# Re-cutting the three scatter lists that build the early count matrix, with matching pool pacing and duplicate-search widths

A Trainium2 kernel in raw Bass, reviewed for correctness before it was run.

## The reference

~~~python
import numpy as np
import jax
import jax.numpy as jnp
def _softmax(x, axis=-1):
    return jax.nn.softmax(x, axis=axis)
def _gelu(x):
    return jax.nn.gelu(x, approximate=True)
def _silu(x):
    return jax.nn.silu(x)
def _sigmoid(x):
    return jax.nn.sigmoid(x)
def _layernorm(x, axis=-1, eps=1e-05):
    m = jnp.mean(x, axis=axis, keepdims=True)
    v = jnp.var(x, axis=axis, keepdims=True)
    return (x - m) / jnp.sqrt(v + eps)
def _scatter_add(tgt, idx, src, axis=0):
    return tgt.at[idx].add(src)
def _segment_sum(src, seg, n):
    return jax.ops.segment_sum(src, seg, n)
kernel_name = 'mk_gnn_resnorm_d4_gnn_r16_d1076e'
def setup_inputs(seed: int=0):
    np.random.seed(seed)
    _w = jnp.asarray
    def _rec_inputs():
        import jax
        import jax.numpy as jnp
        _gk = jax.random.key(seed)
        x = -0.0003713 + 1 * jax.random.normal(jax.random.fold_in(_gk, 1), (6250, 128), jnp.float32)
        _s = jax.random.randint(jax.random.fold_in(_gk, 2), (50000,), 0, 6250, jnp.int32)
        _d = jax.random.randint(jax.random.fold_in(_gk, 3), (50000,), 0, 6250, jnp.int32)
        _loop = jnp.arange(6250, dtype=jnp.int32)
        src = jnp.concatenate([_s, _d, _loop])
        dst = jnp.concatenate([_d, _s, _loop])
        _o = jnp.argsort(dst, stable=True)
        src = src[_o]
        dst = dst[_o]
        edge_weight = jax.random.uniform(jax.random.fold_in(_gk, 12), (106250,), jnp.float32, 0.0, 0.999998)
        return (x, src, dst, edge_weight)
    x, src, dst, edge_weight = _rec_inputs()
    def _L0_gnn_setup():
        import jax, jax.numpy as jnp
        import numpy as np
        N = 6250
        E = 100000
        D_IN = 128
        D_HID = 128
        D_OUT = 128
        def _sage_conv(h, src, dst, Wl, bl, Wr):
            msgs = h[src]
            agg = jax.ops.segment_sum(msgs, dst, num_segments=N)
            deg = jax.ops.segment_sum(jnp.ones((src.shape[0],), h.dtype), dst, num_segments=N)
            agg = agg / jnp.maximum(deg, 1.0)[:, None]
            return agg @ Wl.T + bl + h @ Wr.T
        key = jax.random.key(seed)
        ks = jax.random.split(key, 8)
        x = jax.random.normal(ks[0], (N, D_IN), dtype=jnp.float32)
        edge_index = jax.random.randint(ks[1], (2, E), 0, N, dtype=jnp.int64)
        s = 0.02
        W1l = jax.random.normal(ks[2], (D_HID, D_IN), dtype=jnp.float32) * s
        b1l = jnp.zeros((D_HID,), dtype=jnp.float32)
        W1r = jax.random.normal(ks[3], (D_HID, D_IN), dtype=jnp.float32) * s
        W2l = jax.random.normal(ks[4], (D_OUT, D_HID), dtype=jnp.float32) * s
        b2l = jnp.zeros((D_OUT,), dtype=jnp.float32)
        W2r = jax.random.normal(ks[5], (D_OUT, D_HID), dtype=jnp.float32) * s
        return {'x': x, 'edge_index': edge_index, 'W1l': W1l, 'b1l': b1l, 'W1r': W1r, 'W2l': W2l, 'b2l': b2l, 'W2r': W2r}
    _L0_gnn_all = _L0_gnn_setup()
    _L0_gnn_in = {k: v for k, v in _L0_gnn_all.items() if k in ('W1l', 'b1l', 'W1r', 'W2l', 'b2l', 'W2r')}
    del _L0_gnn_all
    def _L1_gnn_setup():
        import jax, jax.numpy as jnp
        import numpy as np
        N_NODES = 6250
        N_EDGES = 100000
        IN_DIM, HID_DIM, OUT_DIM = (128, 64, 128)
        def gcn_conv(x, edge_index, W, b):
            n = x.shape[0]
            loop = jnp.arange(n, dtype=edge_index.dtype)
            src = jnp.concatenate([edge_index[0], loop])
            dst = jnp.concatenate([edge_index[1], loop])
            deg = jax.ops.segment_sum(jnp.ones_like(dst, dtype=x.dtype), dst, num_segments=n)
            dinv = jnp.where(deg > 0, jax.lax.rsqrt(deg), 0.0)
            norm = dinv[src] * dinv[dst]
            h = x @ W
            msg = h[src] * norm[:, None]
            agg = jax.ops.segment_sum(msg, dst, num_segments=n)
            return agg + b
        key = jax.random.key(seed)
        k1, k2, k3, k4 = jax.random.split(key, 4)
        x = jax.random.normal(k1, (N_NODES, IN_DIM), dtype=jnp.float32)
        edge_index = jax.random.randint(k2, (2, N_EDGES), 0, N_NODES, dtype=jnp.int32)
        W_conv = jax.random.normal(k3, (IN_DIM, HID_DIM), dtype=jnp.float32) * (1.0 / np.sqrt(IN_DIM))
        b_conv = jnp.zeros((HID_DIM,), dtype=jnp.float32)
        W_lin = jax.random.normal(k4, (HID_DIM, OUT_DIM), dtype=jnp.float32) * (1.0 / np.sqrt(HID_DIM))
        b_lin = jnp.zeros((OUT_DIM,), dtype=jnp.float32)
        return {'x': x, 'edge_index': edge_index, 'W_conv': W_conv, 'b_conv': b_conv, 'W_lin': W_lin, 'b_lin': b_lin}
    _L1_gnn_all = _L1_gnn_setup()
    _L1_gnn_in = {k: v for k, v in _L1_gnn_all.items() if k in ('W_conv', 'b_conv', 'W_lin', 'b_lin')}
    del _L1_gnn_all
    def _L2_gnn_setup():
        import jax, jax.numpy as jnp
        import numpy as np
        N_NODES = 6250
        def gcn_conv(x, edge_index, W, b):
            n = x.shape[0]
            h = x @ W
            loop = jnp.arange(n, dtype=edge_index.dtype)
            src = jnp.concatenate([edge_index[0], loop])
            dst = jnp.concatenate([edge_index[1], loop])
            deg = jax.ops.segment_sum(jnp.ones_like(dst, dtype=h.dtype), dst, num_segments=n)
            dinv = jnp.where(deg > 0, jax.lax.rsqrt(deg), 0.0)
            norm = dinv[src] * dinv[dst]
            msg = h[src] * norm[:, None]
            out = jax.ops.segment_sum(msg, dst, num_segments=n)
            return out + b
        key = jax.random.key(seed)
        k1, k2, k3, k4 = jax.random.split(key, 4)
        nfeat = nhid = 128
        x = jax.random.normal(k1, (N_NODES, nfeat), dtype=jnp.float32)
        edge_index = jax.random.randint(k2, (2, 40000), 0, N_NODES, dtype=jnp.int64)
        s = 1.0 / np.sqrt(nfeat)
        W1 = jax.random.normal(k3, (nfeat, nhid), dtype=jnp.float32) * s
        W2 = jax.random.normal(k4, (nhid, nhid), dtype=jnp.float32) * s
        b1 = jnp.zeros((nhid,), dtype=jnp.float32)
        b2 = jnp.zeros((nhid,), dtype=jnp.float32)
        return {'x': x, 'edge_index': edge_index, 'W1': W1, 'b1': b1, 'W2': W2, 'b2': b2}
    _L2_gnn_all = _L2_gnn_setup()
    _L2_gnn_in = {k: v for k, v in _L2_gnn_all.items() if k in ('W1', 'b1', 'W2', 'b2')}
    del _L2_gnn_all
    def _L3_gnn_setup():
        import jax, jax.numpy as jnp
        import numpy as np
        LN_EPS = 1e-05
        K = 3
        NUM_LAYERS = 3
        key = jax.random.key(seed)
        ks = jax.random.split(key, 6)
        N, E, D = (3125, 40000, 128)
        node = jax.random.normal(ks[0], (N, D), dtype=jnp.float32)
        edge_index = jax.random.randint(ks[1], (2, E), 0, N, dtype=jnp.int32)
        edge_attr = jax.random.uniform(ks[2], (E,), dtype=jnp.float32)
        batch_ptr = jnp.sort(jax.random.randint(ks[3], (11,), 0, N, dtype=jnp.int32))
        W = jax.random.normal(ks[4], (NUM_LAYERS, K + 1, D, D), dtype=jnp.float32) / np.sqrt(D)
        bias = jnp.zeros((NUM_LAYERS, D), dtype=jnp.float32)
        gamma = jnp.ones((NUM_LAYERS, D), dtype=jnp.float32)
        beta = jnp.zeros((NUM_LAYERS, D), dtype=jnp.float32)
        return {'node': node, 'edge_index': edge_index, 'edge_attr': edge_attr, 'batch_ptr': batch_ptr, 'W': W, 'bias': bias, 'gamma': gamma, 'beta': beta}
    _L3_gnn_all = _L3_gnn_setup()
    _L3_gnn_in = {k: v for k, v in _L3_gnn_all.items() if k in ('batch_ptr', 'W', 'bias', 'gamma', 'beta')}
    del _L3_gnn_all
    return {'x': x, 'src': src, 'dst': dst, 'edge_weight': edge_weight, 'L0_gnn_W1l': _L0_gnn_in['W1l'], 'L0_gnn_b1l': _L0_gnn_in['b1l'], 'L0_gnn_W1r': _L0_gnn_in['W1r'], 'L0_gnn_W2l': _L0_gnn_in['W2l'], 'L0_gnn_b2l': _L0_gnn_in['b2l'], 'L0_gnn_W2r': _L0_gnn_in['W2r'], 'L1_gnn_W_conv': _L1_gnn_in['W_conv'], 'L1_gnn_b_conv': _L1_gnn_in['b_conv'], 'L1_gnn_W_lin': _L1_gnn_in['W_lin'], 'L1_gnn_b_lin': _L1_gnn_in['b_lin'], 'L2_gnn_W1': _L2_gnn_in['W1'], 'L2_gnn_b1': _L2_gnn_in['b1'], 'L2_gnn_W2': _L2_gnn_in['W2'], 'L2_gnn_b2': _L2_gnn_in['b2'], 'L3_gnn_batch_ptr': _L3_gnn_in['batch_ptr'], 'L3_gnn_W': _L3_gnn_in['W'], 'L3_gnn_bias': _L3_gnn_in['bias'], 'L3_gnn_gamma': _L3_gnn_in['gamma'], 'L3_gnn_beta': _L3_gnn_in['beta']}
def reference(x, src, dst, edge_weight, L0_gnn_W1l, L0_gnn_b1l, L0_gnn_W1r, L0_gnn_W2l, L0_gnn_b2l, L0_gnn_W2r, L1_gnn_W_conv, L1_gnn_b_conv, L1_gnn_W_lin, L1_gnn_b_lin, L2_gnn_W1, L2_gnn_b1, L2_gnn_W2, L2_gnn_b2, L3_gnn_batch_ptr, L3_gnn_W, L3_gnn_bias, L3_gnn_gamma, L3_gnn_beta):
    import jax
    import jax.numpy as jnp
    def _L0_gnn_ref(x, edge_index, W1l, b1l, W1r, W2l, b2l, W2r):
        import jax, jax.numpy as jnp
        import numpy as np
        N = 6250
        E = 100000
        D_IN = 128
        D_HID = 128
        D_OUT = 128
        def _sage_conv(h, src, dst, Wl, bl, Wr):
            msgs = h[src]
            agg = jax.ops.segment_sum(msgs, dst, num_segments=N)
            deg = jax.ops.segment_sum(jnp.ones((src.shape[0],), h.dtype), dst, num_segments=N)
            agg = agg / jnp.maximum(deg, 1.0)[:, None]
            return agg @ Wl.T + bl + h @ Wr.T
        src, dst = (edge_index[0], edge_index[1])
        h = jax.nn.relu(_sage_conv(x, src, dst, W1l, b1l, W1r))
        return _sage_conv(h, src, dst, W2l, b2l, W2r)
    def _L1_gnn_ref(x, edge_index, W_conv, b_conv, W_lin, b_lin):
        import jax, jax.numpy as jnp
        import numpy as np
        N_NODES = 6250
        N_EDGES = 100000
        IN_DIM, HID_DIM, OUT_DIM = (128, 64, 128)
        def gcn_conv(x, edge_index, W, b):
            n = x.shape[0]
            loop = jnp.arange(n, dtype=edge_index.dtype)
            src = jnp.concatenate([edge_index[0], loop])
            dst = jnp.concatenate([edge_index[1], loop])
            deg = jax.ops.segment_sum(jnp.ones_like(dst, dtype=x.dtype), dst, num_segments=n)
            dinv = jnp.where(deg > 0, jax.lax.rsqrt(deg), 0.0)
            norm = dinv[src] * dinv[dst]
            h = x @ W
            msg = h[src] * norm[:, None]
            agg = jax.ops.segment_sum(msg, dst, num_segments=n)
            return agg + b
        h = gcn_conv(x, edge_index, W_conv, b_conv)
        h = jax.nn.relu(h)
        return h @ W_lin + b_lin
    def _L2_gnn_ref(x, edge_index, W1, b1, W2, b2):
        import jax, jax.numpy as jnp
        import numpy as np
        N_NODES = 6250
        def gcn_conv(x, edge_index, W, b):
            n = x.shape[0]
            h = x @ W
            loop = jnp.arange(n, dtype=edge_index.dtype)
            src = jnp.concatenate([edge_index[0], loop])
            dst = jnp.concatenate([edge_index[1], loop])
            deg = jax.ops.segment_sum(jnp.ones_like(dst, dtype=h.dtype), dst, num_segments=n)
            dinv = jnp.where(deg > 0, jax.lax.rsqrt(deg), 0.0)
            norm = dinv[src] * dinv[dst]
            msg = h[src] * norm[:, None]
            out = jax.ops.segment_sum(msg, dst, num_segments=n)
            return out + b
        h = jax.nn.relu(gcn_conv(x, edge_index, W1, b1))
        out = gcn_conv(h, edge_index, W2, b2)
        return out
    def _L3_gnn_ref(node, edge_index, edge_attr, batch_ptr, W, bias, gamma, beta):
        import jax, jax.numpy as jnp
        import numpy as np
        LN_EPS = 1e-05
        K = 3
        NUM_LAYERS = 3
        N = node.shape[0]
        src, dst = (edge_index[0], edge_index[1])
        deg = jax.ops.segment_sum(edge_attr, dst, num_segments=N)
        dinv = jnp.where(deg > 0, jax.lax.rsqrt(jnp.where(deg > 0, deg, 1.0)), 0.0)
        w = dinv[src] * edge_attr * dinv[dst]
        h = node
        for l in range(NUM_LAYERS):
            out = h @ W[l, 0]
            x = h
            for k in range(1, K + 1):
                x = jax.ops.segment_sum(w[:, None] * x[src], dst, num_segments=N)
                out = out + x @ W[l, k]
            out = out + bias[l]
            y = h + out
            mu = jnp.mean(y, axis=-1, keepdims=True)
            var = jnp.mean(jnp.square(y - mu), axis=-1, keepdims=True)
            y = (y - mu) * jax.lax.rsqrt(var + LN_EPS) * gamma[l] + beta[l]
            h = jax.nn.relu(y)
        return h
    edge_index = jnp.stack([src, dst])
    x = _layernorm(x + _L0_gnn_ref(x, edge_index, L0_gnn_W1l, L0_gnn_b1l, L0_gnn_W1r, L0_gnn_W2l, L0_gnn_b2l, L0_gnn_W2r), axis=-1)
    x = _layernorm(x + _L1_gnn_ref(x, edge_index, L1_gnn_W_conv, L1_gnn_b_conv, L1_gnn_W_lin, L1_gnn_b_lin), axis=-1)
    x = _layernorm(x + _L2_gnn_ref(x, edge_index, L2_gnn_W1, L2_gnn_b1, L2_gnn_W2, L2_gnn_b2), axis=-1)
    x = _layernorm(x + _L3_gnn_ref(x, edge_index, edge_weight, L3_gnn_batch_ptr, L3_gnn_W, L3_gnn_bias, L3_gnn_gamma, L3_gnn_beta), axis=-1)
    return x
_drawn_inputs = setup_inputs
def setup_inputs(seed=0):
    import zlib
    import numpy as np
    out = dict(_drawn_inputs(seed))
    spreads = {'L0_gnn_b1l': (0.0, 0.335),
     'L0_gnn_b2l': (0.0, 0.1),
     'L1_gnn_b_conv': (0.0, 0.1),
     'L1_gnn_b_lin': (0.0, 0.1),
     'L2_gnn_b1': (0.0, 0.1),
     'L2_gnn_b2': (0.0, 0.1),
     'L3_gnn_bias': (0.0, 0.1),
     'L3_gnn_gamma': (1.0, 0.2),
     'L3_gnn_beta': (0.0, 0.1)}
    factors = {'L0_gnn_W1l': 6.652}
    for name, (base, spread) in spreads.items():
        noise = np.random.default_rng([zlib.crc32(name.encode()), seed]).standard_normal(out[name].shape)
        drawn = base * np.exp(spread * noise) if base else spread * noise
        out[name] = jnp.asarray(drawn.astype(out[name].dtype))
    for name, factor in factors.items():
        out[name] = (out[name] * factor).astype(out[name].dtype)
    return out
~~~

## The kernel before

This version passed the check below.

Parts that the change does not touch are left out, as marked.

~~~python
import concourse.bass as bass
from concourse import mybir
from contextlib import ExitStack
import itertools
F32 = mybir.dt.float32
I32 = mybir.dt.int32
BF16 = mybir.dt.bfloat16
ALU = mybir.AluOpType
ACT = mybir.ActivationFunctionType
P = 128
N, D, E = 6250, 128, 106250
D1 = 64
TILES = -(-N // P)
LAST = N - (TILES - 1) * P
CHUNKS = 832
STEPS = CHUNKS + TILES - 1
CG = 7
FULL = E // P
REST = E - FULL * P
NQ = 16
AHEAD = 32
RING = 64
SUB = 8
BATCH = 4
BODY = 16
GT = 7
GROUPS = TILES // GT
PAD_DST = 1 << 20
EPS = 1e-5
HOPS = 3
LAYERS = 3
LINKS = 16
STAGES = 5
assert RING >= AHEAD + 32 and RING >= NQ + TILES - 1 and STEPS % BODY == 0
assert CHUNKS % RING == 0 and TILES % GT == 0
CHP = 36
STP = CHP
MIX = 16
BIAS = 16
RB = 3
HOTS = 27
HB = 3
WIN = 64
LOWS = [min(max((15 * c - 56) >> 1, 0), 2 * P - WIN) for c in range(CHP)]
LEAD, TRAIL = 6, 8
GAP = 4
FAR = 8
QUOTA = [32, 154, 72, 142, 132]
SLOTS = 6
UNIT = 4
ZQ = 2
NEAR = 40
WIDE = 680
WALK = 15
STG = 14
FH = 5
assert STP % HB == 0 and HOTS % HB == 0 and 2 * MIX + 4 == CHP
KINDS = [0, 1, 2, 3, 4] + ["hop1", "hop2", "hop3"] * LAYERS
class Split:
    def __init__(self, sparse, dense, lead=LEAD, trail=TRAIL, gap=GAP, last=GAP):
        self.sparse, self.dense, self.lead, self.trail = sparse, dense, lead, trail
        self.ns = sum(sparse)
        assert self.ns + sum(dense) == TILES and not any(w % 2 for w in sparse)
        self.starts = [sum(dense[:k]) for k in range(len(dense) + 1)]
        self.pairs = self.ns // 2
        self.batches = self.pairs * STP // HB
        self.mm = sum(dense) * TILES
        self.beats = self.mm // 11
        order = [(-(-sum(dense[:k + 1]) * TILES * self.beats // self.mm) - 1, 0, self.ns + self.starts[k], w, k)
                 for k, w in enumerate(dense)]
        order += [(self.beat_of(sum(sparse[:q + 1]) // 2 * STP // HB - 1), 1, sum(sparse[:q]), w, q)
                  for q, w in enumerate(sparse)]
        self.order = sorted(order)
        self.ng = len(order)
        self.rank = {(o[1], o[4]): r for r, o in enumerate(self.order)}
        self.turns = [self.order[0][0] + 1]
        for o in self.order[1:-1]:
            self.turns.append(max(o[0] + 1, self.turns[-1] + gap))
        self.turns.append(max(self.order[-1][0] + 1, self.turns[-1] + last))
        self.zeros = 7 * (len(dense) - 1) + -(-TILES // (28 if dense[-1] == 1 else 7))
        self.zeros_short = 4 * len(dense)
    def place_of(self, m):
        k = sum(self.starts[i] * TILES <= m for i in range(1, len(self.dense)))
        return k, m - self.starts[k] * TILES
    def beat_of(self, batch):
        return self.lead + batch * (self.beats - self.lead - self.trail) // self.batches
    def batches_by(self, beat):
        return sum(self.beat_of(i) <= beat for i in range(self.batches))
    def moved_on(self, r):
        return min(self.batches_by(self.turns[r] + 1), self.batches) + FH
    def group(self, pair):
        q = 0
        while sum(self.sparse[:q + 1]) <= 2 * pair:
            q += 1
        return q
PARTS = 3
FIRST = Split([4, 4], [4] * 9 + [3, 2], 108, -6)
EARLY = Split([4, 4], [4] * 9 + [3, 2], 12, 8)
LATE = Split([4, 4, 4, 4, 2], [4] * 7 + [3], 9, -2, last=2)
SECOND = Split([4, 4], [4] * 9 + [3, 2], 12, 8, FAR, FAR)
SPLITS = [FIRST, SECOND] + [EARLY] * 3 + [LATE] * 9
CUTS = [0, 3, 7, len(EARLY.dense)]
NC = len(CUTS) - 1
AHEAD_OF_ROWS = 60
class Lanes:
    def __init__(self, chunk0, chunk1, lo, hi):
        self.edge0, self.lane, self.lo, self.hi = chunk0 * P, chunk1 - chunk0, lo, hi
        self.width = NEAR + self.lane + NEAR + 1
        assert NEAR < self.lane <= self.edge0
LISTS = [Lanes(chunk0, chunk1, (EARLY.ns + 4 * CUTS[i]) * P, min((EARLY.ns + 4 * CUTS[i + 1]) * P, N))
         for i, (chunk0, chunk1) in enumerate(((132, 347), (334, 619), (607, CHUNKS)))]
LISTS.append(Lanes(300, CHUNKS, LATE.ns * P, N))
LOADS = 6 * (NC - 1) + 10 + 2 * NC
MORE_LOADS = 15
FROM = [SPLITS[max(a - 1, 0)] for a in range(STG)]
GROUP0 = [sum(p.ng for p in SPLITS[:a]) for a in range(STG + 1)]
BATCH0 = [sum(p.batches for p in SPLITS[:a]) for a in range(STG + 1)]
PAIR0 = [sum(p.pairs for p in SPLITS[:a]) for a in range(STG + 1)]
BEAT0 = [sum(p.beats for p in SPLITS[:a]) for a in range(STG + 1)]
UNIT0 = [sum(len(SPLITS[i].dense) * FROM[i].ng for i in range(a)) for a in range(STG + 1)]
DENSE = [(a, k) for a in range(STG) for k in range(len(SPLITS[a].dense))]
SPARSE = [(a, q) for a in range(STG) for q in range(len(SPLITS[a].sparse))]
DENSE_AT = {g: i for i, g in enumerate(DENSE)}
SPARSE_AT = {g: i for i, g in enumerate(SPARSE)}
MOST = max(p.pairs for p in SPLITS)
NS = TILES - 1
RBLOCKS = -(-((TILES + 1) // 2) // RB)
WBLOCKS = -(-MOST // RB)
WINDOW = 40
PAIRS = (TILES + 1) // 2
EDGES = E + 66 * P
BOUNDS = [(max(0, 17 * P * n - 1500) // (P * P), min((17 * P * n + 1500) // (P * P), CG - 1)) for n in range(1, TILES)]
SPAN = CHP - WALK
WB = SPAN // HB
assert SPAN % HB == 0 and HOTS * WIN <= (SPAN - 7) * P and SPAN >= MIX + 3 and SPAN >= BODY
AHEAD_UNITS = 6
AHEAD_OF_FLAG = 100
HOLD = 16
WALK_HELD, SWEEP_HELD, LAST_HELD = 160, 432, 544
SHIFTS = 8
def pace(a, c):
    p = SPLITS[a]
    m = p.beat_of(c // HB) * p.mm // p.beats
    k, m = p.place_of(min(m, p.mm - 1))
    ends = itertools.accumulate(o[3] * p.dense[k] for o in FROM[a].order)
    return k * FROM[a].ng + sum(e <= m for e in ends) - AHEAD_UNITS
def turning(beat):
    return [(a, r) for a in range(STG) if 0 <= beat - BEAT0[a] < 2 * SPLITS[a].beats
            for r in range(SPLITS[a].ng) if BEAT0[a] + SPLITS[a].turns[r] == beat]
def unit_turn(a, k, u):
    return UNIT0[a] + k * FROM[a].ng + u
def ln_turn(a, r):
    return sum(SPLITS[i].ng for i in (1, 2, 4, 7, 10) if i < a) + (r * 2 if a == STG - 1 else r)
def xo_turn(a, r):
    return sum(SPLITS[i].ng for i in (0, 1, 2, 3, 4, 7, 10) if i < a) + r
def turns_back(kind):
    return kind not in (3, 4, "hop3")
def turn_no(a, r):
    return sum(SPLITS[i].ng for i in range(a) if turns_back(KINDS[i])) + r
ROWS = ["L0_gnn_b1l", "L0_gnn_b2l", "L1_gnn_b_lin", "L2_gnn_b1", "L2_gnn_b2"]
SQUARE = ["L0_gnn_W1l", "L0_gnn_W1r", "L0_gnn_W2l", "L0_gnn_W2r"]
def program(nc, A, out):
    ctx = ExitStack()
    with ctx:
        def sb(name, shape, dt=F32):
            return ctx.enter_context(nc.sbuf_tensor(name, shape, dt))
        def pb(name, shape):
            return ctx.enter_context(nc.psum_tensor(name, shape, F32))
        def sem(name):
            return ctx.enter_context(nc.semaphore(name))
        tables = [nc.dram_tensor(f"table{i}", (TILES * P, D), F32, kind="Internal").ap() for i in range(2)]
        table = tables[0]
        dst_pad = nc.dram_tensor("dst_pad", (CG * P, P), F32, kind="Internal").ap()
        wgt_pad = nc.dram_tensor("wgt_pad", (CG * P, P), F32, kind="Internal").ap()
        src_pad = nc.dram_tensor("src_pad", (CG * P, P), F32, kind="Internal").ap()
        e_dst, e_src = (nc.dram_tensor(n, (EDGES,), I32, kind="Internal").ap() for n in ("e_dst", "e_src"))
        e_wgt = nc.dram_tensor("e_wgt", (EDGES,), F32, kind="Internal").ap()
        counts = nc.dram_tensor("counts", (len(EARLY.dense) * P, TILES * 512), BF16, kind="Internal").ap()
        weights = nc.dram_tensor("weights", (len(LATE.dense) * P, TILES * 512), F32, kind="Internal").ap()
        x_kept = nc.dram_tensor("x_kept", (TILES, P, D), F32, kind="Internal").ap().rearrange("t p d -> p t d")
# ... lines 181 to 202 left out
        same = sb("same", [P, NC])
        lane_idx = [sb(f"lane_idx{i}", [P, p.lane], I32) for i, p in enumerate(LISTS)]
        lane_val = [sb(f"lane_val{i}", [P, p.lane], F32 if i == NC else BF16) for i, p in enumerate(LISTS)]
        f_src = sb("f_src", [P, MOST * CHP], I32)
        f_wgt = sb("f_wgt", [P, MOST * CHP])
        f_dst = sb("f_dst", [P, TILES, SPAN])
        f_win = sb("f_win", [P, MOST, CHP])
        lows = sb("lows", [P, 1, CHP])
# ... lines 211 to 236 left out
        stage = sb("stage", [P, RING], I32)
        hot = sb("hot", [P, SPAN, P])
        windows = hot[:, :, :].rearrange("p s (h d) -> p (s h) d", d=WIN)
        rest_of = hot[:, SPAN - 7:SPAN, :]
        zz = sb("zz", [P, 4 * GT, D])
        zin = zz[:, 0:2 * GT, :]
# ... lines 243 to 258 left out
        w3 = sb("w3", [P, LAYERS * (HOPS + 1), D])
        rows = sb("rows", [P, len(ROWS), D])
        rows3 = sb("rows3", [P, 3, LAYERS, D])
        ident = sb("ident", [P, P])
# ... lines 263 to 345 left out
        DEG = STEPS
# ... lines 347 to 371 left out
        def zero(eng, split, matrix_, zeroed, deep):
            for i in range(split.zeros):
# ... lines 374 to 379 left out
                else:
                    of = of.rearrange("p (b n) -> p b n", n=512)[:, h * 28:min(h * 28 + 28, TILES), 0:P]
                    eng.dma_start(of, zz[:, 0:min(28, TILES - h * 28), :]).then_inc(zeroed[i % deep], 16)
        def zero_short(eng, split, matrix_, zeroed, deep):
            for i in range(split.zeros_short):
# ... lines 385 to 416 left out
        def _(sp):
# ... lines 418 to 424 left out
            def lane_load(to, a, p):
                whole_ = min((E - p.edge0) // p.lane, P)
                rest, n, at = E - p.edge0 - whole_ * p.lane, NEAR + 1, NEAR + p.lane
                rows_ = a[p.edge0:p.edge0 + whole_ * p.lane].rearrange("(p t) -> p t", t=p.lane)
                sp.dma_start(to[0:whole_, NEAR:at], rows_).then_inc(lanes_in, 16)
                ahead = min(whole_ + 1, P)
                rows_ahead = a[p.edge0 - p.lane:p.edge0 + (ahead - 1) * p.lane].rearrange("(p t) -> p t", t=p.lane)
                sp.dma_start(to[0:ahead, 0:NEAR], rows_ahead[:, p.lane - NEAR:p.lane]).then_inc(lanes_in, 16)
                if whole_ == P:
                    rows_ = a[p.edge0 + p.lane:p.edge0 + (P + 1) * p.lane].rearrange("(p t) -> p t", t=p.lane)
                    sp.dma_start(to[:, at:at + n], rows_[:, 0:n]).then_inc(lanes_in, 16)
                    return
                sp.dma_start(to[0:whole_ - 1, at:at + n], rows_[1:whole_, 0:n]).then_inc(lanes_in, 16)
                last = a[E - rest:E].rearrange("(p t) -> p t", p=1)
                sp.dma_start(to[whole_ - 1:whole_, at:at + min(rest, n)], last[:, 0:min(rest, n)]).then_inc(lanes_in, 16)
                sp.dma_start(to[whole_:whole_ + 1, NEAR:NEAR + rest], last).then_inc(lanes_in, 16)
            sp.wait_ge(v_nat, 1)
            lane_load(lanes[0][1].bitcast(I32), d, LISTS[0])
# ... lines 443 to 445 left out
            for i in range(1, NC):
                lane_load(lanes[i][1].bitcast(I32), d, LISTS[i])
                lane_load(lanes[i][4].bitcast(I32), s, LISTS[i])
            for i, at in enumerate([p.edge0 for p in LISTS] + [p.edge0 + p.lane * P for p in LISTS[:NC - 1]]):
                sp.dma_start(first_dst[:, i:i + 1], d[at:at + 1].rearrange("(p e) -> p e", p=1)).then_inc(lanes_in, 16)
            for to, a, tail in ((e_dst, d, pad_i), (e_src, s, zflat.bitcast(I32)), (e_wgt, w, zflat)):
# ... lines 452 to 460 left out
            def fast():
                wait_zeroed(sp, zeroed_counts, ZQ, EARLY.zeros_short)
                zero(sp, LATE, weights, zeroed_weights, 1)
                sp.wait_ge(lanes_free, 1)
# ... lines 465 to 469 left out
                for a in range(STG):
                    m = weights if a >= STAGES else counts
                    if a == STAGES:
                        sp.wait_ge(scattered[NC], LISTS[NC].lane * 16)
                    for k, w in enumerate(SPLITS[a].dense):
                        if a == 0 and k in CUTS:
                            sp.wait_ge(scattered[CUTS.index(k)], LISTS[CUTS.index(k)].lane * 16)
                        of = m[k * P:(k + 1) * P, :].rearrange("p (b n) -> p b n", n=512)
                        for u in range(FROM[a].ng):
                            n = unit_turn(a, k, u)
                            first, nb = FROM[a].order[u][2], FROM[a].order[u][3]
                            if a == STAGES and n < UNIT0[a] + SLOTS:
                                sp.wait_ge(unit_used, UNIT0[a])
                                sp.wait_ge(batch_done, BATCH0[a])
                            elif n >= SLOTS:
                                sp.wait_ge(unit_used, n - SLOTS + 1)
                            if a == STG - 1 and k == 0 and u == SLOTS:
                                sp.dma_start(x_of(a + 1)[:, :, :], x_kept).then_inc(f_back, 16)
                            to = (room_short if a < STAGES else room)[:, n % SLOTS, 0:nb * w * P].rearrange("p (b n) -> p b n", b=nb)
                            sp.dma_start(to, of[:, first:first + nb, 0:w * P]).then_inc(unit_in[n % SLOTS], 16)
                sp.wait_ge(f_out, (LATE.ng + (LATE.dense[-1] > 1)) * 16)
            def whole(way):
                sp.wait_ge(e_out, 96)
# ... lines 493 to 503 left out
                sp.dma_start(table_v, xres[:, :, :]).then_inc(x_copied, 16)
                def dense(way, a, kind, layer):
                    rows_in = {0: hcur, 1: acc, 2: acc, 3: acc, "hop1": ring, "hop2": ring}.get(kind)
                    with sp.Fori(0, GROUPS) as g:
# ... lines 508 to 517 left out
                    if kind == 4:
                        sp.dma_start(x_kept, hcur[:, :, :]).then_inc(kept, 16)
                stages(sp, way, dense)
                total = STAGES + LAYERS * HOPS
                sp.wait_ge(tb_ready, total * GROUPS)
                for g in range(GROUPS):
                    sl = slice(g * GT, (g + 1) * GT)
                    sp.dma_start(xres[:, sl, :], x_kept[:, sl, :]).then_inc(back, 16)
                for g in range(GROUPS):
                    sp.wait_ge(tb_ready, total * GROUPS + g + 1)
                    lo, hi = g * GT, min((g + 1) * GT, TILES - 1)
                    sp.dma_start(out_v[:, lo:hi, :], acc[:, lo:hi, :]).then_inc(out_done, 16)
                sp.dma_start(out[(TILES - 1) * P:N, :], acc[0:LAST, TILES - 1, :]).then_inc(out_done, 16)
                sp.wait_ge(out_done, (GROUPS + 1) * 16)
            ways(sp, "sp", fast, whole)
        @block.gpsimd
        def _(pool):
            pool.iota(iota_i[:, :], pattern=[[1, P]], base=0, channel_multiplier=0).then_inc(g_const, 1)
            pool.iota(ci[:, :], pattern=[[P, CG]], base=0, channel_multiplier=1).then_inc(g_const, 1)
            pool.iota(step_i, pattern=[[1, STEPS]], base=0, channel_multiplier=0).then_inc(g_const, 1)
            pool.memset(ones[:, :], 1.0).then_inc(g_const, 1)
            pool.memset(ident[:, :], 0.0).then_inc(g_const, 1)
            pool.wait_ge(g_const, 5)
            pool.affine_select(out=ident[:, :], in_=ident[:, :], compare_op=ALU.not_equal, fill=1.0, base=0,
                               pattern=[[-1, P]], channel_multiplier=1).then_inc(g_const, 1)
            for c in range(CHP):
                pool.memset(lows[:, :, c:c + 1], float(LOWS[c])).then_inc(g_lows, 1)
            def scatter(which, i):
                m = (weights if which == NC else counts).rearrange("s (n a) -> (s n) a", a=1)
                pool.indirect_dma_start(
                    out=m, out_offset=bass.IndirectOffsetOnAxis(ap=lane_idx[which][:, i:i + 1], axis=0),
                    in_=lane_val[which][:, i:i + 1], in_offset=None).then_inc(scattered[which], 16)
            def held(n):
                if n % HOLD == 0 and WALK_HELD <= n < SWEEP_HELD and n < WALK_HELD + HOLD * -(-TILES // 4):
                    pool.wait_ge(pe_step, min(4 * ((n - WALK_HELD) // HOLD + 1), TILES))
                if n % HOLD == 0 and SWEEP_HELD <= n < LAST_HELD:
                    pool.wait_ge(unit_used, min(4 * ((n - SWEEP_HELD) // HOLD + 1), CUTS[1] * FROM[0].ng))
                if n % HOLD == 0 and n >= LAST_HELD:
                    pool.wait_ge(unit_used, min(CUTS[1] * FROM[0].ng + 4 * ((n - LAST_HELD) // HOLD + 1), (CUTS[2] - 2) * FROM[0].ng))
            pool.wait_ge(lanes_ready, 1)
            wait_zeroed(pool, zeroed_counts, ZQ, 4 * CUTS[1])
            for i in range(AHEAD_OF_ROWS):
                scatter(0, i)
            pool.wait_ge(off_ready, 1)
            pool.wait_ge(e_out, 96)
            blocks = [(k, rows_d.bitcast(I32), e_dst) for k in range(RBLOCKS)]
            blocks += [(k, rows_w, e_wgt) for k in range(RBLOCKS)] + [(k, rows_s.bitcast(I32), e_src) for k in range(WBLOCKS)]
            for k, rows_, pad in blocks:
                n = min(RB * CHP, (PAIRS - 1 - k * RB) * CHP + MIX + 3)
                runs = pad.rearrange("(e a) -> e a", a=1)
                pool.indirect_dma_start(out=rows_[0:n, k, :], out_offset=None, in_=runs[:, :],
                                        in_offset=bass.IndirectOffsetOnAxis(ap=off_i[0:n, k:k + 1], axis=0)
                                        ).then_inc(window_rows if pad is e_dst and k < WBLOCKS else fast_rows, 16)
            for i in range(AHEAD_OF_ROWS, AHEAD_OF_FLAG):
                scatter(0, i)
            def fast():
                for i in range(AHEAD_OF_FLAG, LISTS[0].lane):
                    held(i)
                    scatter(0, i)
                for which in range(1, NC):
                    pool.wait_ge(lanes_ready, which + 1)
                    wait_zeroed(pool, zeroed_counts, ZQ, 4 * CUTS[which + 1])
                    for i in range(LISTS[which].lane):
                        held(sum(p.lane for p in LISTS[:which]) + i)
                        scatter(which, i)
                pool.wait_ge(lanes_ready, NC + 1)
                assert sum(QUOTA) == LISTS[NC].lane
                for a, p in enumerate(SPLITS):
                    rows_from = A["x"] if a == 0 else tables[a % 2]
                    if a:
                        pool.wait_ge(rows_out, GROUP0[a] * 16)
                    if a == 0:
                        wait_zeroed(pool, zeroed_weights, 1, LATE.zeros)
                    put = 0
                    for c in range(p.pairs * CHP):
# ... lines 593 to 596 left out
                        if a and c % 2 == 0 and pace(a, c) > 0:
                            pool.wait_ge(unit_used, UNIT0[a] + pace(a, c))
                        pool.indirect_dma_start(out=ring_f[:, slot, :], out_offset=None, in_=rows_from[:, :],
                                                in_offset=bass.IndirectOffsetOnAxis(ap=f_src[:, c:c + 1], axis=0)
# ... lines 601 to 641 left out
        def _(act):
            for i, n in enumerate(SQUARE):
                act.dma_start(wraw[:, i, :], A[n]).then_inc(in_w, 16)
            act.dma_start(wc[:, :], A["L1_gnn_W_conv"]).then_inc(in_w, 16)
# ... lines 646 to 649 left out
            act.dma_start(w3[:, :, :], A["L3_gnn_W"].rearrange("l k i o -> i (l k) o")).then_inc(in_w, 16)
            for i, n in enumerate(ROWS):
                act.dma_start(rows[:, i, :], A[n].partition_broadcast(P)).then_inc(in_w, 16)
            for i, n in enumerate(("bias", "gamma", "beta")):
                act.dma_start(rows3[:, i, :, :], A["L3_gnn_" + n].partition_broadcast(P)).then_inc(in_w, 16)
            act.wait_ge(v_nat, 1)
            act.wait_ge(in_edges, 48)
            zero_short(act, EARLY, counts, zeroed_counts, ZQ)
            def root_degrees():
                act.wait_ge(v_steps, 2)
                act.activation(dtmp[:, :, :], dtmp[:, :, :], ACT.Sqrt).then_inc(a_deg, 1)
            def fast():
# ... lines 662 to 664 left out
                for a in range(STG):
                    for r in range(SPLITS[a].ng):
                        post(a, r)
            def sums_out(a, r):
# ... lines 669 to 673 left out
                else:
                    act.wait_ge(unit_used, unit_turn(a, k + 1, 0))
                zT = zT4[G % 2][:, 0:w, :].rearrange("p t d -> p (t d)")
                if G >= 2:
                    act.wait_ge(lin_done, G - 1)
                if a <= 2 and G - GROUP0[1] >= 2:
                    act.wait_ge(narrow_ps, min(G - GROUP0[1] - 1, SECOND.ng))
                act.activation(zT, bank[:, 0:w * P], ACT.Copy).then_inc(z_done, 1)
            def soon(a, r):
                p = SPLITS[a]
                return KINDS[a] in (4, "hop3") and 0 < r < p.ng and p.order[r][0] <= p.turns[r - 1] + 1
            def post(a, r):
                kind, G, p = KINDS[a], GROUP0[a] + r, SPLITS[a]
# ... lines 687 to 748 left out
            def whole(way):
                root_degrees()
                stages(act, way, dense)
                with act.Fori(0, GROUPS) as g:
                    root(act, g + (3 + LAYERS) * GROUPS)
            def dense(way, a, kind, layer):
                if kind == 0:
                    act.wait_ge(v_tabs, 1)
                    wait_zeroed(act, zeroed_counts, ZQ, EARLY.zeros_short)
                def quarter(a, it, q):
                    act.wait_ge(pe_step, way.step(a) + it * RING + ((q + 1) * NQ - RING))
# ... lines 760 to 827 left out
        def _(pe):
# ... lines 829 to 836 left out
            ins.then_inc(p_unfit, 1)
            pe.wait_ge(in_w, 16 * (10 + len(ROWS) + 3))
            for i in range(4):
                last = pe.transpose(pstep[0][:, i * P:(i + 1) * P], wraw[:, i, :], ident[:, :])
# ... lines 841 to 965 left out
            def sweep(a, p, m):
# ... lines 967 to 997 left out
                if o == nb - 1:
                    ins.then_inc(unit_used, 1)
            def selves(a, bank, first, w, shared=False):
                for i in range(w):
# ... lines 1002 to 1052 left out
            def mixed(a, r):
# ... lines 1054 to 1077 left out
                ins.then_inc(lin_done, 1)
            def dense(way, a, kind, layer):
                walk(way, a, True, 0, CHUNKS // NQ)
                walk(way, a, False, CHUNKS // NQ, STEPS // NQ)
                n = 2 * GT if uses_h(kind) else GT
                with pe.Fori(0, GROUPS) as g:
# ... lines 1084 to 1115 left out
            def whole(way):
                general()
                stages(pe, way, dense)
            ways(pe, "pe", fast, whole)
        @block.vector
        def _(dve):
            V = nc.vector
# ... lines 1123 to 1134 left out
            V.memset(zflat, 0.0).then_inc(v_nat, 1)
            V.memset(zero_col[:, :, :], 0.0)
            dve.wait_ge(g_const, 6)
            V.tensor_copy(iota[:, :], iota_i[:, :])
            V.tensor_copy(ident_short[:, :], ident[:, :])
            link(V.tensor_copy(number[:, :], ci[:, :]))
            link(V.tensor_copy(spare_i[:, 0:1], number[:, 0:1]))
            link(V.tensor_single_scalar(spare_i[:, 1:2], spare_i[:, 0:1], 3, ALU.arith_shift_right))
            link(V.tensor_single_scalar(spare_i[:, 2:3], spare_i[:, 0:1], 7, ALU.bitwise_and))
            link(V.tensor_copy(spare[:, :], spare_i[:, 1:3]))
            link(V.tensor_scalar(spare[:, 0:1], spare[:, 0:1], float(N), None, ALU.add))
            link(V.tensor_scalar(spare[:, 1:2], spare[:, 1:2], 160.0, None, ALU.mult))
            def summed(which):
                p, val = LISTS[which], lane_val[which][:, :]
                dst, eq, src, key, mask, lost = lanes[which][0:6]
                mid = slice(NEAR, NEAR + p.lane)
                link(V.tensor_copy(dst, eq.bitcast(I32)))
                link(V.tensor_copy(src, mask.bitcast(I32)))
                link(V.tensor_scalar(key, dst, dst[:, NEAR:NEAR + 1], None, ALU.subtract))
                if which < NC:
                    link(V.tensor_scalar(mask, dst, float(N), None, ALU.is_lt))
                    link(V.tensor_tensor(eq[:, mid], dst[:, mid], dst[:, 2 * NEAR + 1:], ALU.is_equal))
                    link(V.tensor_scalar(lost[:, mid], key[:, mid], float(WIDE), None, ALU.is_ge))
                    link(V.tensor_tensor(eq[:, mid], eq[:, mid], lost[:, mid], ALU.add))
                    link(V.tensor_tensor(eq[:, mid], eq[:, mid], mask[:, mid], ALU.mult))
                    V.reduce_sum(same[:, which:which + 1], eq[:, mid], axis=mybir.AxisListType.X).then_inc(v_same, 1)
                    dve.wait_ge(v_same, which + 1)
                    link(V.memset(val, 1.0))
                else:
                    wide = lanes[NC][6]
                    link(V.tensor_copy(val, wide[:, mid]))
                link(V.scalar_tensor_tensor(key, key, float(TILES * P), src, ALU.mult, ALU.add))
                link(V.memset(lost, 0.0))
                n, at_once = NEAR + p.lane, SHIFTS if which < NC else SHIFTS // 2
                assert at_once * n + NEAR <= SPAN * P and at_once * p.lane <= TILES * D - 1792
                found = spread(hot_flat, 0, (n, at_once), (1, n))
                for k in range(1, NEAR + 1, at_once):
                    link(V.tensor_tensor(found, spread(key, 0, (0, at_once), (1, n)), spread(key, k, (1, at_once), (1, n)),
                                         ALU.is_equal))
                    later = spread(hot_flat, NEAR, (n, at_once), (1, p.lane))
                    if which == NC:
                        some = spread(oflat, 1792, (p.lane, at_once), (1, p.lane))
                        link(V.tensor_tensor(some, later, spread(wide, NEAR + k, (1, at_once), (1, p.lane)), ALU.mult))
                        later = some
                    earlier = spread(hot_flat, NEAR - k, (n - 1, at_once), (1, p.lane))
                    V.reduce_sum(mask[:, mid], later.rearrange("p k l -> p l k"), axis=mybir.AxisListType.X)
                    link(V.reduce_sum(eq[:, mid], earlier.rearrange("p k l -> p l k"), axis=mybir.AxisListType.X))
                    V.tensor_tensor(val, val, mask[:, mid], ALU.add)
                    link(V.tensor_tensor(lost[:, mid], lost[:, mid], eq[:, mid], ALU.add))
            def place(which):
                p, val = LISTS[which], lane_val[which][:, :]
                l_dst, l_dst2, l_src, l_f0, l_f1, l_i5, l_i6 = (v[:, NEAR:NEAR + p.lane] for v in lanes[which][0:7])
                l_si, l_hi, l_di, l_lo = (v.bitcast(I32) for v in (l_dst, l_src, l_i5, l_i6))
                link(V.tensor_scalar(l_f0, l_dst, float(p.hi), None, ALU.is_lt))
                link(V.tensor_scalar(l_f1, l_dst, float(p.lo), None, ALU.is_ge))
                link(V.tensor_tensor(l_f0, l_f0, l_f1, ALU.mult))
                link(V.tensor_scalar(l_i5, l_i5, 0.5, None, ALU.is_lt))
                link(V.tensor_tensor(l_f0, l_f0, l_i5, ALU.mult))
                link(V.tensor_tensor(val, val, l_f0, ALU.mult))
                link(V.tensor_single_scalar(l_lo, step_i[:, 0:p.lane], 255, ALU.bitwise_and))
                link(V.tensor_copy(l_f1, l_lo))
                apart = float(CUTS[which] * 512) if which < NC else 0.0
                link(V.tensor_scalar(l_f1, l_f1, spare[:, 1:2], apart, ALU.add, ALU.add))
                link(V.tensor_scalar(l_dst, l_dst, float(-(LATE if which == NC else EARLY).ns * P), None, ALU.add))
                if which == NC - 1:
                    link(V.tensor_scalar(l_dst2, l_dst, float(EARLY.starts[-2] * P), float(P), ALU.is_ge, ALU.mult))
                    link(V.tensor_tensor(l_dst, l_dst, l_dst2, ALU.add))
                link(V.tensor_tensor(l_dst, l_dst, l_f1, ALU.subtract))
# ... lines 1203 to 1221 left out
                link(V.tensor_single_scalar(l_lo, l_di, 511, ALU.bitwise_and))
                link(V.tensor_tensor(lane_idx[which][:, :], l_hi, l_lo, ALU.add))
                dve.sem_inc(lanes_ready, 1)
            dve.wait_ge(lanes_in, 16 * 6)
# ... lines 1226 to 1229 left out
            for lo in range(CG):
                at = [n for n, w in enumerate(BOUNDS) if w[0] == lo]
                if at:
                    V.memset(from_[:, at[0] + 1:at[-1] + 2], float(lo * P * P))
            for (lo, hi) in sorted(set(BOUNDS)):
                at = [n for n, w in enumerate(BOUNDS) if w == (lo, hi)]
                link(V.memset(over[:, 0, at[0]:at[-1] + 1], float((hi - lo + 1) * P * P) - 0.5))
            dve.wait_ge(in_edges, 48)
            link(V.tensor_copy(dnat, dnat_i))
            for n0 in range(0, NS, 6):
                some = range(n0, min(n0 + 6, NS))
                for i, n in enumerate(some):
                    lo, hi = BOUNDS[n]
                    ins = V.tensor_scalar(below[:, i * 2 * P:i * 2 * P + (hi - lo + 1) * P],
                                          dnat[:, lo:hi + 1, :].rearrange("p k e -> p (k e)"), float((n + 1) * P), None, ALU.is_lt)
                link(ins)
                for i, n in enumerate(some):
                    ins = V.reduce_sum(begun[:, n + 1:n + 2], below[:, i * 2 * P:i * 2 * P + (BOUNDS[n][1] - BOUNDS[n][0] + 1) * P],
                                       axis=mybir.AxisListType.X)
# ... lines 1249 to 1273 left out
            for k in range(RBLOCKS):
                at = [begun[:, min(2 * RB * k + 2 * i, NS):min(2 * RB * k + 2 * i, NS) + 1] for i in range(3)]
                V.tensor_tensor(off_f[:, 1, k:k + 1], at[1], at[0], ALU.subtract)
                link(V.tensor_tensor(off_f[:, 2, k:k + 1], at[2], at[1], ALU.subtract))
# ... lines 1278 to 1284 left out
            dve.wait_ge(lanes_in, 16 * LOADS)
            for which in range(1, NC):
                summed(which)
            link(V.tensor_tensor(low_at[:, 1, 0:1], off_f[:, 0, 0:1], off_f[:, 0, 1:2], ALU.add))
            link(V.tensor_scalar(low_at[:, 1, 0:1], low_at[:, 1, 0:1], float(2 * P), None, ALU.mult))
# ... lines 1290 to 1292 left out
            link(V.tensor_copy(low_at[:, 0, 0:1], low_i[:, :]))
            link(V.tensor_scalar(low_at[:, 0, 0:1], low_at[:, 0, 0:1], 0.0, float(2 * P - WIN), ALU.max, ALU.min))
            for k in range(WBLOCKS):
                link(V.tensor_scalar(low_at[:, 2, k:k + 1], low_at[:, 1, 0:1], float(2 * P * RB * k), None, ALU.add))
# ... lines 1297 to 1313 left out
            link(V.tensor_scalar(flag[:, 0:1], bounds[:, 0:1], float(LISTS[0].lo), None, ALU.is_lt))
            for col, at, op in (*[(i, p.lo, ALU.is_lt) for i, p in enumerate(LISTS) if i],
                                *[(NC + 1 + i, p.hi, ALU.is_ge) for i, p in enumerate(LISTS[:NC - 1])]):
                link(V.tensor_scalar(flag[:, 1:2], bounds[:, col:col + 1], float(at), None, op))
# ... lines 1318 to 1535 left out
            def post(a, r):
# ... lines 1537 to 1542 left out
                if G >= 2:
                    dve.wait_ge(x_rdy, min(G - 1, GROUP0[STG - 1]))
                if kind in (1, 2, 4, "hop2"):
                    row = rows3[:, 0, layer:layer + 1, :] if kind == "hop2" else rows[:, kind:kind + 1, :]
                    then(V.tensor_tensor(xo, xo, row.broadcast_to([P, w, D]), ALU.add))
                if 1 <= G <= GROUP0[STAGES - 1] + 1:
                    dve.wait_ge(rows_out, min(G, GROUP0[STAGES - 1]) * 16)
                dve.wait_ge(lin_done, G + 1)
                rest = t_bank[1][:, 0:w * P].rearrange("p (t d) -> p t d", d=D)
# ... lines 1552 to 1570 left out
                if kind == "hop1" and layer == 0:
                    dve.wait_ge(f_kept, SPLITS[STAGES - 1].ng * 16)
                if kind in ("hop1", "hop2"):
                    ins = scaled_sum(xo, lambda j: xo[:, j, :])
# ... lines 1575 to 1661 left out
            def dense(way, a, kind, layer):
# ... lines 1663 to 1687 left out
                def finished(g):
                    G = a * GROUPS + g
# ... lines 1690 to 1780 left out
            def final():
                total = STAGES + LAYERS * HOPS
                for g in range(GROUPS):
                    G = g + total * GROUPS
# ... lines 1785 to 1796 left out
_INS = ["x", "src", "dst", "edge_weight", "L0_gnn_W1l", "L0_gnn_b1l", "L0_gnn_W1r", "L0_gnn_W2l", "L0_gnn_b2l",
        "L0_gnn_W2r", "L1_gnn_W_conv", "L1_gnn_b_conv", "L1_gnn_W_lin", "L1_gnn_b_lin", "L2_gnn_W1", "L2_gnn_b1",
        "L2_gnn_W2", "L2_gnn_b2", "L3_gnn_W", "L3_gnn_bias", "L3_gnn_gamma", "L3_gnn_beta"]
def kernel(**inputs):
# ... lines 1801 to 1805 left out
    for name in _INS:
        a = np.ascontiguousarray(inputs[name])
        arrays[f"in_{name}"] = a
        A[name] = nc.dram_tensor(f"in_{name}", a.shape, mybir.dt.from_np(a.dtype), kind="ExternalInput").ap()
    out = nc.dram_tensor("out", (N, D), F32, kind="ExternalOutput").ap()
# ... lines 1811 to 1814 left out
~~~

## The change

The dense part of the first stages reads a count matrix that the pool engine fills by indirect scatters, in three lists that each own a run of dense groups. The change makes the first list smaller, with two groups and 146 lanes, so the sweep can start earlier; the last list takes the remaining work. The pool's pacing against `unit_used` becomes one schedule. The number of shifts compared at once in the duplicate search is now chosen per list, so that it fits the `hot` scratch.

~~~diff
--- before.py
+++ after.py
@@ -98,18 +98,18 @@
 EARLY = Split([4, 4], [4] * 9 + [3, 2], 12, 8)
 LATE = Split([4, 4, 4, 4, 2], [4] * 7 + [3], 9, -2, last=2)
 SECOND = Split([4, 4], [4] * 9 + [3, 2], 12, 8, FAR, FAR)
 SPLITS = [FIRST, SECOND] + [EARLY] * 3 + [LATE] * 9
-CUTS = [0, 3, 7, len(EARLY.dense)]
+CUTS = [0, 2, 6, len(EARLY.dense)]
 NC = len(CUTS) - 1
 AHEAD_OF_ROWS = 60
 class Lanes:
     def __init__(self, chunk0, chunk1, lo, hi):
         self.edge0, self.lane, self.lo, self.hi = chunk0 * P, chunk1 - chunk0, lo, hi
         self.width = NEAR + self.lane + NEAR + 1
         assert NEAR < self.lane <= self.edge0
 LISTS = [Lanes(chunk0, chunk1, (EARLY.ns + 4 * CUTS[i]) * P, min((EARLY.ns + 4 * CUTS[i + 1]) * P, N))
-         for i, (chunk0, chunk1) in enumerate(((132, 347), (334, 619), (607, CHUNKS)))]
+         for i, (chunk0, chunk1) in enumerate(((132, 278), (266, 551), (538, CHUNKS)))]
 LISTS.append(Lanes(300, CHUNKS, LATE.ns * P, N))
 LOADS = 6 * (NC - 1) + 10 + 2 * NC
 MORE_LOADS = 15
 FROM = [SPLITS[max(a - 1, 0)] for a in range(STG)]
@@ -135,10 +135,10 @@
 assert SPAN % HB == 0 and HOTS * WIN <= (SPAN - 7) * P and SPAN >= MIX + 3 and SPAN >= BODY
 AHEAD_UNITS = 6
 AHEAD_OF_FLAG = 100
 HOLD = 16
-WALK_HELD, SWEEP_HELD, LAST_HELD = 160, 432, 544
-SHIFTS = 8
+WALK_HELD, SWEEP_HELD = 176, 448
+SHIFTS = 8, 5, 4
 def pace(a, c):
     p = SPLITS[a]
     m = p.beat_of(c // HB) * p.mm // p.beats
     k, m = p.place_of(min(m, p.mm - 1))
@@ -549,12 +549,10 @@
                     in_=lane_val[which][:, i:i + 1], in_offset=None).then_inc(scattered[which], 16)
             def held(n):
                 if n % HOLD == 0 and WALK_HELD <= n < SWEEP_HELD and n < WALK_HELD + HOLD * -(-TILES // 4):
                     pool.wait_ge(pe_step, min(4 * ((n - WALK_HELD) // HOLD + 1), TILES))
-                if n % HOLD == 0 and SWEEP_HELD <= n < LAST_HELD:
-                    pool.wait_ge(unit_used, min(4 * ((n - SWEEP_HELD) // HOLD + 1), CUTS[1] * FROM[0].ng))
-                if n % HOLD == 0 and n >= LAST_HELD:
-                    pool.wait_ge(unit_used, min(CUTS[1] * FROM[0].ng + 4 * ((n - LAST_HELD) // HOLD + 1), (CUTS[2] - 2) * FROM[0].ng))
+                if n % HOLD == 0 and n >= SWEEP_HELD:
+                    pool.wait_ge(unit_used, min(4 * ((n - SWEEP_HELD) // HOLD + 1), (CUTS[2] - 2) * FROM[0].ng))
             pool.wait_ge(lanes_ready, 1)
             wait_zeroed(pool, zeroed_counts, ZQ, 4 * CUTS[1])
             for i in range(AHEAD_OF_ROWS):
                 scatter(0, i)
@@ -1164,9 +1162,9 @@
                     wide = lanes[NC][6]
                     link(V.tensor_copy(val, wide[:, mid]))
                 link(V.scalar_tensor_tensor(key, key, float(TILES * P), src, ALU.mult, ALU.add))
                 link(V.memset(lost, 0.0))
-                n, at_once = NEAR + p.lane, SHIFTS if which < NC else SHIFTS // 2
+                n, at_once = NEAR + p.lane, next(d for d in SHIFTS if d * (NEAR + p.lane) + NEAR <= SPAN * P)
                 assert at_once * n + NEAR <= SPAN * P and at_once * p.lane <= TILES * D - 1792
                 found = spread(hot_flat, 0, (n, at_once), (1, n))
                 for k in range(1, NEAR + 1, at_once):
                     link(V.tensor_tensor(found, spread(key, 0, (0, at_once), (1, n)), spread(key, k, (1, at_once), (1, n)),
~~~

## The check

The check is the build for the chip, then a run in the instruction-level simulator with its race detector on. The run must end, and the outputs must be finite and agree with the reference within bounds. The ways it can end:

A. it passes
B. a data race: two accesses to the same memory (SBUF, PSUM or DRAM) that nothing orders, a PSUM bank conflict among them
C. a semaphore race: a wait that different increments can meet, or an increment or clear that is not ordered with a wait and can change what the wait sees
D. deadlock or hang: instructions wait on each other for ever, whether the build finds the cycle, the simulator stops, or the run times out
E. NaN or inf turns up in an output or on the way
F. wrong values: finite, but they differ from the reference by more than the check allows
G. a read of memory that was never written or still holds another tile's data, or an access out of bounds
H. the build refuses the kernel: no space, an operand or instruction that the hardware rules do not allow, or a check of the builder such as low-precision accumulation
I. the chip stops the program with an error

## The review, before the run

**Shapes.** The lanes go from 215/285/225 to 146/285/294, so the sum stays 725 and the `lane_idx` and `lane_val` space does not grow. `SPAN * P` is 2688.
- List 0: n = 186, and 8 shifts need 1528.
- List 1: n = 325, and 8 shifts need 2640.
- List 2: n = 334; 8 shifts would need 2712, so 5 are taken (1710).
- List 3: n = 572; 5 shifts would need 2900, so 4 are taken, as before.

All of 8, 5 and 4 divide NEAR = 40. The largest key index is lane + 79, below the width of lane + 81. Safe.

**Loads.** List 2 starts at edge 68864 with 37386 edges left, so `whole_` is 127 and `rest` is 48. `min(rest, n)` is 41 and partition 127 takes the tail. There are still five DMAs per array, so `LOADS` holds. List 3 already runs with `whole_` = 127.

**Coverage.** Nodes 1024, 2048 and 4096 begin near edges 17408, 34816 and 69632. The margins are 512 to 896 edges against a spread of about 120 to 150, so the fast path should be kept.

**Deadlock.** List 1 ends at n = 430 and `SWEEP_HELD` is 448, so those waits fall in list 2. The ceiling is `(CUTS[2] - 2) * FROM[0].ng` = 4 * 13 = 52 units, which is groups 0 to 3. These need only `scattered[0]` and `scattered[1]`, both fully issued by then. 52 units are 784 steps of the sweep, about beat 71, before the first sparse batch at beat 108. `WALK_HELD` moves into list 1 and waits on the same `pe_step` progress as before. Safe.

**Readers.** SP waits for `scattered[CUTS.index(k)]` at k = 0, 2 and 6, in program order. Reads of group 2 therefore follow lists 0 and 1.

**Spare cells: the place that deserves the least trust.** An entry that is masked out (destination outside lo..hi, or a merged duplicate) is still scattered, with value 0, to a spare cell. Its source row is `N + (p >> 3)`. Its column is `(t & 255) + 160 * (p & 7) + apart`, from `spare[:, 1:2]` and `apart = float(CUTS[which] * 512)`. A group is 512 columns (`bitwise_and` with 511).

For list 0, `apart` is 0 and t reaches 145, so columns reach 145 + 1120 = 1265. Before the change list 0 owned groups 0 to 2, columns 0..1535, and its maximum of 1334 fitted. Now it owns groups 0 and 1, columns 0..1023, and the spare columns run into group 2.

These entries exist. Lane 127 covers edges 35438..35583, whose destinations are past node 2048, so all of them are masked. Its very first scatter goes to column 1120. Lane 126 crosses 1024 from t = 64.

The pool's only guard against the zero fill is `wait_zeroed(pool, zeroed_counts, ZQ, 4 * CUTS[1])`, now 8 parts instead of 12. With four parts per group, that covers groups 0 and 1. Group 2 is cleared by parts 8 to 11, on DMAs issued from ScalarE. The pool's waits `lanes_ready`, `off_ready` and `e_out` in list 0 do not follow those completions in any visible code. The Trainium skill's page "DMA: Bandwidth & Descriptors" says only a completion semaphore orders such DMAs. The scatter and the zero fill of group 2 therefore write the same DRAM bytes unordered.

Both write zero, so the result would not change; a race detector would still object. The earlier version scattered list 0 while later groups were still being cleared and passed, so the detector does not treat the scatter as covering all of `counts`. The `apart` term suggests that spare positions matter to it. If it ignores indirect destinations, the version passes.

Lists 1 and 2 stay inside their own groups: columns up to 2399 (group 4 of 2..5) and up to 4447 (group 8 of 6..10).

**Numerics.** Values and masks are unchanged; the largest key, 680 * 6272, stays below 2^24.

Chances: A 0.22, B 0.66, C 0.02, D 0.03, E 0.01, F 0.02, G 0.02, H 0.02, I 0.00.

Forecast: B

## The result

The version failed with a data race.

~~~text
RaceCondition: Single-core race (core 0)
WRITE(counts) without proper synchronization with prior op WRITE(counts) that updates scattered0 to 16, but this WRITE only waited on scattered0 >= 0. Both are SDMA packets (numbered per (queue, engine) ring, over the whole run, in the order their producers registered them): prior is packet #0 on SWDGE queue 0 (qPoolDynamic) engine 15; current is packets on HWDGE queue of Activation (qActDynamicHW) engines 0,1,2,3,4,5,6,7,8,9,10,11,12,13,14,15 (#29 on engine 0): different DMA queues, and nothing but a waited semaphore orders packets across queues. Remedy: wait the earlier DMA's semaphore befor [cut]
Prior Instruction I-3868 :  PL DMACopy out=[dt.bfloat16@counts_set:[[1, 35323904], [1, 1]]] in=[dt.bfloat16@lane_val0_set:[[146, 128], [1, 1]], dt.int32@lane_idx0_set:[[146, 128], [1, 1]], R[Pool_last_index_3866]] queue=qPoolDynamic mode=Copy oob_is_err=True cce_op=AluOpType.bypass single_packet=False ant_dge_precooked=False  update:S[scattered0]+=16
Current Instruction I-26114 : ACT DMACopy wait:S[zeroed_counts1]>=80 out=[dt.bfloat16@counts_set+6441344:[[25088, 128], [1, 6272]]] in=[dt.bfloat16@zz_set:[[7168, 128], [1, 6272]]] queue=qActDynamicHW mode=Copy oob_is_err=True cce_op=AluOpType.bypass single_packet=False ant_dge_precooked=True  update:S[zeroed_counts1]+=16
  F
~~~

## The repair

A later version passed the same check. Against the failing version:

~~~diff
--- before.py
+++ after.py
@@ -1135,19 +1135,19 @@
             dve.wait_ge(g_const, 6)
             V.tensor_copy(iota[:, :], iota_i[:, :])
             V.tensor_copy(ident_short[:, :], ident[:, :])
             link(V.tensor_copy(number[:, :], ci[:, :]))
             link(V.tensor_copy(spare_i[:, 0:1], number[:, 0:1]))
             link(V.tensor_single_scalar(spare_i[:, 1:2], spare_i[:, 0:1], 3, ALU.arith_shift_right))
             link(V.tensor_single_scalar(spare_i[:, 2:3], spare_i[:, 0:1], 7, ALU.bitwise_and))
             link(V.tensor_copy(spare[:, :], spare_i[:, 1:3]))
             link(V.tensor_scalar(spare[:, 0:1], spare[:, 0:1], float(N), None, ALU.add))
-            link(V.tensor_scalar(spare[:, 1:2], spare[:, 1:2], 160.0, None, ALU.mult))
+            link(V.tensor_scalar(spare[:, 1:2], spare[:, 1:2], 128.0, None, ALU.mult))
             def summed(which):
                 p, val = LISTS[which], lane_val[which][:, :]
                 dst, eq, src, key, mask, lost = lanes[which][0:6]
                 mid = slice(NEAR, NEAR + p.lane)
                 link(V.tensor_copy(dst, eq.bitcast(I32)))
                 link(V.tensor_copy(src, mask.bitcast(I32)))
                 link(V.tensor_scalar(key, dst, dst[:, NEAR:NEAR + 1], None, ALU.subtract))
                 if which < NC:
                     link(V.tensor_scalar(mask, dst, float(N), None, ALU.is_lt))
@@ -1183,19 +1183,19 @@
                 p, val = LISTS[which], lane_val[which][:, :]
                 l_dst, l_dst2, l_src, l_f0, l_f1, l_i5, l_i6 = (v[:, NEAR:NEAR + p.lane] for v in lanes[which][0:7])
                 l_si, l_hi, l_di, l_lo = (v.bitcast(I32) for v in (l_dst, l_src, l_i5, l_i6))
                 link(V.tensor_scalar(l_f0, l_dst, float(p.hi), None, ALU.is_lt))
                 link(V.tensor_scalar(l_f1, l_dst, float(p.lo), None, ALU.is_ge))
                 link(V.tensor_tensor(l_f0, l_f0, l_f1, ALU.mult))
                 link(V.tensor_scalar(l_i5, l_i5, 0.5, None, ALU.is_lt))
                 link(V.tensor_tensor(l_f0, l_f0, l_i5, ALU.mult))
                 link(V.tensor_tensor(val, val, l_f0, ALU.mult))
-                link(V.tensor_single_scalar(l_lo, step_i[:, 0:p.lane], 255, ALU.bitwise_and))
+                link(V.tensor_single_scalar(l_lo, step_i[:, 0:p.lane], 127, ALU.bitwise_and))
                 link(V.tensor_copy(l_f1, l_lo))
                 apart = float(CUTS[which] * 512) if which < NC else 0.0
                 link(V.tensor_scalar(l_f1, l_f1, spare[:, 1:2], apart, ALU.add, ALU.add))
                 link(V.tensor_scalar(l_dst, l_dst, float(-(LATE if which == NC else EARLY).ns * P), None, ALU.add))
                 if which == NC - 1:
                     link(V.tensor_scalar(l_dst2, l_dst, float(EARLY.starts[-2] * P), float(P), ALU.is_ge, ALU.mult))
                     link(V.tensor_tensor(l_dst, l_dst, l_dst2, ALU.add))
                 link(V.tensor_tensor(l_dst, l_dst, l_f1, ALU.subtract))
                 link(V.tensor_tensor(l_dst, l_dst, l_f0, ALU.mult))
~~~

## Which parts matter

Each of these was run through the same check:

- only the part of the repair at lines 1144 to 1144 (from `link(V.tensor_scalar(spare[:, 1:2], spare[:, 1:2], 160.0, None, ALU.mu`) of the failing version: failed with a data race, as before
- only the part of the repair at lines 1192 to 1192 (from `link(V.tensor_single_scalar(l_lo, step_i[:, 0:p.lane], 255, ALU.bitwis`) of the failing version: failed with a data race, as before

## Why

**The cause.** A masked-out entry is still scattered, with value 0, to a spare cell. The cell's column comes from three lines that the change left alone:

- `link(V.tensor_scalar(spare[:, 1:2], spare[:, 1:2], 160.0, None, ALU.mult))`
- `link(V.tensor_single_scalar(l_lo, step_i[:, 0:p.lane], 255, ALU.bitwise_and))`
- `apart = float(CUTS[which] * 512) if which < NC else 0.0`

The column is `(t & 255) + 160 * (p & 7) + apart`, with 512 columns to a dense group. In list 0 `apart` is 0.

With 215 lanes the maximum column was 214 + 1120 = 1334. That fits three groups (columns 0..1535). `CUTS = [0, 2, 6, len(EARLY.dense)]` leaves list 0 two groups, 0..1023. Its maximum is now 145 + 1120 = 1265, inside group 2.

The same cut lowers the pool's guard, `wait_zeroed(pool, zeroed_counts, ZQ, 4 * CUTS[1])`, from 12 clearing parts to 8. Parts 8 to 11 clear group 2, and list 0 no longer waits for them.

**The message, decoded.** `counts` has 49 * 512 = 25088 columns per row, so one group holds 128 * 25088 = 3211264 elements. The fill starts at 6441344 = 2 * 3211264 + 3 * 6272. That is group 2, fourth quarter, part 11. Its wait, `S[zeroed_counts1]>=80`, fits five earlier odd parts at 16 each.

The prior write takes `scattered0` to 16, so it is the first scatter of list 0. Its lane 127 is masked and has spare row 6250 + 15 = 6265 and column 1120. Row 6265 lies in source tile 48, whose block starts at 48 * 512 = 24576, beyond 3 * 6272 = 18816. The cell is therefore in exactly the bytes that part 11 clears. The pool waited only for parts 0 to 7, and by the message ScalarE's fill had waited only for `scattered0 >= 0`, which is no wait at all. Nothing orders the two writes.

**The repair.** With factor 128 and mask 127, the maximum column is 127 + 128 * 7 = 1023, the last column of group 1. Every spare cell of list 0 then lies in a group whose clearing the pool has awaited. This cures the overlap and does not merely quiet the check.

Both lines are needed, and the runs of the parts decide that:

- With the factor alone, t reaches 145 and the maximum is 145 + 896 = 1041, still in group 2.
- With the mask alone, the maximum is 127 + 1120 = 1247, also in group 2.

With the repair, list 1 stays in columns 1024..2047 and list 2 in 3072..4095. In lists longer than 128, a lane now reuses a spare cell every 128 steps. That version passed, and in the count lists all such writes are zero.

`SHIFTS`, `held` and the loads enter neither the column formula nor the guard, and the passing version keeps them as they are. The chunk bounds, also kept, do enter: they set how far t reaches and which lanes are masked.

**Not settled.** The body of `zero_short` and the code that turns a column into an offset are left out. The layout is inferred from the reader's rearrange and agrees with the message. The tool names engine 15, not the lane. Lane 127 fits it, but a merged duplicate at step 0 of another lane cannot be excluded. A longer wait, `4 * (CUTS[1] + 1)` for list 0, should also order the writes (not run), at the price of a later start.

## On a chip

On a chip the two writes are as unordered as the checker says, but both put zero into the cell, so by the code the cell's own value does not depend on which lands last. The Trainium skill's page "DMA: Bandwidth & Descriptors" says that transfers below 512 B are done as read-modify-write. A 2-byte scatter might therefore put back uncleared neighbouring bytes after the fill, but no run here shows that or how many bytes it would cover.

## The review in hindsight

The review was right, and the step that decided it was working out the largest spare column for list 0: "so columns reach 145 + 1120 = 1265", against the 1024 columns that list 0 now owns. It then tied this to the guard, "now 8 parts instead of 12", and named the scatter that the tool reports, the first of list 0, with lane 127 and column 1120 as the offending cell (the tool prints neither).

It also closed the strongest objection correctly. The old version scattered list 0 while later groups were still being cleared, so the detector could not be treating each scatter as a write to all of `counts`. That left the detector either going by actual indices or ignoring indirect destinations, and the review kept a chance for the second.

One step further was available from the same lines. The spare row `N + (p >> 3)` always falls in source tile 48, so only the last quarter of a group can be hit. That narrows "parts 8 to 11" to part 11, which is the part in the message. The review has no real flaw.

## What to carry to other kernels

When a buffer is re-cut into smaller shares, recompute the reach of every address formula that was sized for the old share, above all for dummy or spare cells that carry no data. Compare each maximum with the region that the adjusted wait really covers; here the region and the wait shrank together, from 1536 columns to 1024, while the formula's maximum fell only from 1334 to 1265. Writing the same value from both sides does not order two DMAs, and the race detector objects all the same. Where several constants set the reach, check their combined maximum: each half of this repair failed alone.
